# A change to a kernel

A Trainium2 kernel in raw Bass. Each change is traced through the code before it is run; then its result is given, and at the end why.

## The kernel

This version passes the check below. Parts that the changes do not touch are left out, as marked.

~~~python
from contextlib import ExitStack
import math
import numpy as np
import concourse.bass as bass
from concourse import mybir
ALU = mybir.AluOpType
ACT = mybir.ActivationFunctionType
F32 = mybir.dt.float32
F32R = mybir.dt.float32r
BF16 = mybir.dt.bfloat16
U16 = mybir.dt.uint16
AX_X = mybir.AxisListType.X
RMAX = bass.bass_isa.ReduceOp.max
P = 128
# ... lines 15 to 22 left out
class Chain:
    def __init__(self, engine, semaphore):
        self.engine, self.semaphore, self.count = engine, semaphore, 0
    def add(self, instruction):
        self.count += 1
        instruction.then_inc(self.semaphore, 1)
        return self.count
    def wait(self, count=None):
        self.engine.wait_ge(self.semaphore, self.count if count is None else count)
def build_program(nc, a, out):
    B, S, D = a["x"].shape
    NT, KT = S // P, D // P
    HEADS = a["L1_xattn_wq"].shape[0] // P
    G = a["L1_xattn_wk"].shape[0] // P
    HPG = HEADS // G
    UNITS = B * G
# ... lines 39 to 41 left out
    H3 = a["L1_ffn_router_w"].shape[0]
    DV3, DK3 = D // H3, D // 2 // H3
    T8 = B * NT
    main = ExitStack()
    with main:
# ... lines 47 to 60 left out
        mhalf = sb("mhalf", [P, 16])
# ... lines 62 to 119 left out
        def lb(name, shape, dt=F32):
            return sb(name, shape, dt, late)
        W3 = lb("W3", [P, KT, 3 * D])
        Wo = lb("Wo", [P, KT, D])
        rw = lb("rw", [P, D, 2])
        rwd = lb("rwd", [P, D])
        cs = lb("cs", [P, B, 2, DK3 // 2])
        st3 = lb("st3", [P, T8, 6])
        mv3 = lb("mv3", [P, T8, 2])
        ve3 = lb("ve3", [P, T8])
        pw3 = lb("pw3", [P, T8])
        h3 = lb("h3", [P, T8, D])
        hT = lb("hT", [P, KT, B, S])
        cv = lb("cv", [P, KT, B, S])
        v3 = lb("v3", [P, T8, D])
# ... lines 135 to 141 stand in the diff
        lm = lb("lm", [P, B, NT * H3])
        same = lb("same", [P, B, NT * H3])
        cnt = lb("cnt", [P, NT * H3])
        m3 = lb("m3", [P, B, NT * H3])
        r3 = lb("r3", [P, B, NT * H3])
        o3 = lb("o3", [P, T8, D])
        big = lb("big", [P, B * NT * D])
        bsq = lb("bsq", [P, T8, D])
        oT = lb("oT", [P, KT, B, S])
        fin = lb("fin", [P, T8, D])
        late.close()
        smooth_dram = nc.dram_tensor("smooth_inverse", (CAT,), F32, kind="Internal").ap()
        bank = [main.enter_context(nc.psum_tensor(f"bank{i}", [P, 512], F32)) for i in range(8)]
        QB, SB, OB, XB = bank[0:4], bank[4:6], bank[6], bank[7]
        XBb = XB[:].bitcast(BF16)
# ... lines 157 to 163 left out
        Ce, Cz = Cflat[:, 0:4 * NT * D // 2], Cflat[:, 4 * NT * D // 2:4 * NT * D]
        kern, Kabs, Kz, Kx = (Pt[:, i // 2, i % 2].rearrange("p (k f) -> p k f", k=KT) for i in range(4))
        kmax = Kx[:, 0]
        X2 = XB[:].rearrange("p (a n) -> p a n", a=2)
        pair = 2 * KT * (S + 1)
        y4f, e4f, z4f = (tmp[:, i:i + 2].rearrange("p a n -> p (a n)").bitcast(BF16)[:, 0:4 * KT * S] for i in (3, 5, 7))
        y4 = y4f.rearrange("p (j c n) -> p j c n", j=4, c=KT)
        xq4 = y4
        lnT = PX[:, :, 1:S + 1]
        xqb, xqT = (tmp[:, i].bitcast(BF16)[:, 0:NT * D].rearrange("p (a n) -> p a n", a=2) for i in (3, 4))
        ACT_NORMS, DVE_NORMS = (0, 1, 2, 3), (4, 5)
# ... lines 175 to 183 stand in the diff
            xq_ready xqT_done xqT_evac ffn_done ffn_read z_ready zT_done lnT_evac y4_ready xq4_ready xh_ready xl_ready
            kabs_ready kmax_ready kq_ready wT_done w_evac pT_done
            qkv_done v_ready var_ready pow_ready nb_ready norm_act tr_done qt_evac hi_ready smax_done max_ready
# ... lines 187 to 193 stand in the diff
            b, g = divmod(u, G)
            b += 1 + (g + 1) // G
            return (b, (g + 1) % G) if b < B else None
        @block.sync
        def _(sp):
# ... lines 199 to 203 left out
            def weights(g):
                if g:
                    sp.wait_ge(s["wT_done"], 4 * g)
                for w, r0, n, blk in (("wq", g * HPG * P, HPG, 0), ("wqx", g * HPG * P, HPG, 2), ("wk", g * P, 1, 4),
                                      ("wv", g * P, 1, 5), ("w_kv_x", g * P, 1, 6), ("w_kv_x", (G + g) * P, 1, 7)):
                    sp.dma_start(wst[:, blk:blk + n], a[f"L1_xattn_{w}"][r0:r0 + n * P, :].rearrange("(j p) d -> p j d", p=P)
# ... lines 210 to 212 left out
                for x in range(2):
                    c0 = (x * HEADS + g * HPG) * P
                    sp.dma_start(wpst[:, :, x, :], a["L1_xattn_wproj"][:, c0:c0 + HPG * P].rearrange("(o p) f -> p o f", p=P)
# ... lines 216 to 227 left out
            for u in range(UNITS):
# ... lines 229 to 239 left out
            sp.wait_ge(s["qkv_done"], 4 * UNITS)
            for n, c0 in (("Wq", 0), ("Wk", D // 2), ("Wv", D), ("Wg", 2 * D)):
                w = a[f"L1_ffn_{n}"]
                sp.dma_start(W3[:, :, c0:c0 + w.shape[1]], w.rearrange("(k p) f -> p k f", p=P)).then_inc(s["w3_loaded"], 16)
# ... lines 244 to 247 left out
            for l in range(B):
                sp.wait_ge(s["fin_ready"], l + 1)
                sp.dma_start(ov[:, l], fin[:, l * NT:(l + 1) * NT]).then_inc(s["out_stored"], 16)
            sp.wait_ge(s["out_stored"], 16 * B)
        @block.tensor
        def _(pe):
# ... lines 254 to 265 left out
            def prepare(b, step):
                if step == 0:
                    pe.wait_ge(s["h_ready"], b + 1)
                    if b == 0:
                        pe.wait_ge(s["consts_ready"], 1)
                        pe.wait_ge(s["rows_loaded"], 16)
                        nc.tensor.transpose(SB[0][:, 0:NROWS], vrow[:], ident[0:NROWS, 0:NROWS]).then_inc(s["rowsT_done"], 1)
# ... lines 273 to 308 left out
            def project(u):
# ... lines 310 to 314 left out
                for t in range(NT):
                    if u:
                        pe.wait_ge(s["max_ready"], 4 * u - 1 + t)
                    A_, B_ = QB[2 * t], QB[2 * t + 1]
# ... lines 319 to 333 left out
            def turn(u):
                pe.wait_ge(s["norm_dve"], NT * (u + 1))
                pe.wait_ge(s["norm_act"], NT * (u + 1))
                pe.wait_ge(s["v_ready"], 2 * (u + 1))
                for o, heads in ((QB[0], (0, 1)), (QB[1], (4, 5)), (QB[2], (2, 3))):
                    for j, h in enumerate(heads):
                        for t in range(NT):
                            last = nc.tensor.transpose(o[:, (j * NT + t) * P:(j * NT + t + 1) * P], Qn[:, t, h, :], ident[:])
                    last.then_inc(s["tr_done"], 1)
            def guard(u):
                for x in range(2):
                    pe.wait_ge(s["hi_ready"], 4 * u + 2 + 2 * x)
                    for t in range(NT):
                        o = GUARD_BANK[x][t]
                        for h in range(HPG):
                            last = nc.tensor.matmul(o[:, h * S:(h + 1) * S], QTh[:, x, h * S + t * P:h * S + (t + 1) * P],
                                                    KTh[:, x, :], start=True, stop=True)
                        last.then_inc(s["smax_done"], 1)
            def scores(u, x, t):
                n = 4 * u + 2 * x + t
                o = SB[n % 2]
                if n >= 2:
                    pe.wait_ge(s["exp_done"], n - 1)
                if t == 0:
                    pe.wait_ge(s["qt_evac"], 4 * (u + 1))
                    pe.wait_ge(s["diag_ready"], 2 * u + x + 1)
                nc.tensor.matmul(o[:], KTt[u % 2][:, x, t * P:(t + 1) * P], QT[u % 2][:, x, :], start=True, stop=False)
                nc.tensor.matmul(o[:], onesb[:], diag[u % 2][:, x].rearrange("p a b -> p (a b)"), start=False, stop=True
                                 ).then_inc(s["st_done"], 1)
            def weigh(u, x, t):
                n = 4 * u + 2 * x + t
                if n:
                    pe.wait_ge(s["o_evac"], n)
                pe.wait_ge(s["exp_done"], 4 * u + 2 * x + 2)
                for h in range(HPG):
                    for k in range(NT):
                        last = nc.tensor.matmul(OB[:, h * (P + 2):h * (P + 2) + P + 1],
                                                Pt[:, x, k, h * S + t * P:h * S + (t + 1) * P], V[u % 2][:, x, k, 0:P + 1],
                                                start=k == 0, stop=k == NT - 1)
                last.then_inc(s["pv_done"], 1)
            def turn_outputs(u):
                pe.wait_ge(s["cq_ready"], u + 1)
                x_free()
                c4 = Cb[:].rearrange("p (t x h c) -> p t x h c", t=NT, x=2, h=HPG)
                for x in range(2):
                    for h in range(HPG):
                        for t in range(NT):
                            j = (x * HPG + h) * NT + t
                            last = nc.tensor.transpose(XBb[:, j * P:(j + 1) * P], c4[:, t, x, h, :], identb[:])
                last.then_inc(s["cT2_done"], 1)
                x_reader.append((s["catT_evac"], u + 1))
            def project_out(b):
                x_free()
                pe.wait_ge(s["w_evac"], 6 * G)
                for t in range(NT):
                    for f in range(CAT // P):
                        last = nc.tensor.matmul(XB[:, t * D:(t + 1) * D], catT[:, f, t * P:(t + 1) * P], WP[:, f, :],
# ... lines 391 to 399 left out
                prepare(0, step)
            project(0)
            prepare(1, 0)
            turn(0)
# ... lines 404 to 427 stand in the diff
                    last.then_inc(s["proj3_done"], 1)
            def turn_outputs3(l):
                pe.wait_ge(s["o_ready"], l + 1)
                if l >= 2:
                    pe.wait_ge(s["oT_evac"], l - 1)
                for c in range(KT):
                    for t in range(NT):
                        last = nc.tensor.transpose(OT3B[l % 2][:, (c * NT + t) * P:(c * NT + t + 1) * P],
                                                   o3[:, l * NT + t, c * P:(c + 1) * P], ident[:])
                last.then_inc(s["oT_done"], 1)
            def project_out3(l):
                pe.wait_ge(s["oT_evac"], l + 1)
                if l >= 2:
                    pe.wait_ge(s["fin_ready"], l - 1)
                for t in range(NT):
                    for k in range(KT):
# ... lines 444 to 453 stand in the diff
                scores(u, 0, 1)
                weights(u + 2, (2,))
                scores(u, 1, 0)
                weights(u + 2, (3,))
                weigh(u, 0, 0)
# ... lines 459 to 484 stand in the diff
            for l in range(B):
                turn_outputs3(l)
                project_out3(l)
        @block.scalar
        def _(act):
            A = nc.scalar.activation
            def prepare_first(b, step):
                if step == 2:
# ... lines 493 to 496 left out
                    for c in range(KT):
                        last = A(A2[:, c], A2[:, c], ACT.Exp, bias=vc("L0_xattn_w", c))
                    last.then_inc(s["exp_ready"], 1)
                    act.wait_ge(s["diff_ready"], 3 * b + 2)
                    A(E2, E2, ACT.Exp).then_inc(s["exp_ready"], 1)
                    act.wait_ge(s["diff_ready"], 3 * b + 3)
                    A(Aw, Aw, ACT.Exp).then_inc(s["exp_ready"], 1)
                    act.wait_ge(s["ew_ready"], b + 1)
                    A(Ew, Ew, ACT.Exp).then_inc(s["exp_ready"], 1)
            def prepare(b, step):
                if step == 0:
                    if b == 0:
                        act.wait_ge(s["kern_loaded"], 16)
                        A(Kabs, kern, ACT.Abs).then_inc(s["kabs_ready"], 1)
                    act.wait_ge(s["kT_done"], b + 1)
                    A(Kk, X2, ACT.Copy).then_inc(s["k_evac"], 1)
                    act.wait_ge(s["cT_done"], b + 1)
                    A(vT[b % 2][:], X2, ACT.Copy).then_inc(s["v_evac"], 1)
                if step == 5:
                    act.wait_ge(s["xqT_done"], b + 1)
                    A(xqT, XBb[:, 0:KT * S].rearrange("p (k t) -> p k t", k=KT), ACT.Copy).then_inc(s["xqT_evac"], 1)
# ... lines 518 to 539 left out
            def weights(g, rounds):
                for n in rounds if g < G else ():
# ... lines 542 to 548 left out
                    A(o, X2, ACT.Copy).then_inc(s["w_evac"], 1)
            def exps(u, x, t):
                n = 4 * u + 2 * x + t
                act.wait_ge(s["st_done"], n + 1)
                if u:
                    act.wait_ge(s["pv_done"], 4 * (u - 1) + 2 * x + 2)
                A(Pt[:, x, t], SB[n % 2][:], ACT.Exp, scale=SCALE).then_inc(s["exp_done"], 1)
            def values(u, t):
                act.wait_ge(s["qkv_done"], 4 * u + 2 * t + 2)
                if u >= 2 and t == 0:
                    act.wait_ge(s["pv_done"], 4 * (u - 1))
                o = V[u % 2]
                A(o[:, 0, t, 0:P], QB[2 * t + 1][:, P:2 * P], ACT.Copy, scale=vc("L1_xattn_wv_scale"))
                A(o[:, 1, t, 0:P], QB[2 * t + 1][:, 3 * P:4 * P], ACT.Copy).then_inc(s["v_ready"], 1)
            def normalise(u, t):
                act.wait_ge(s["nb_ready"], NT * u + t + 1)
                for h in ACT_NORMS:
                    last = A(Qn[:, t, h, :], head(t, h), ACT.Identity, scale=rs[:, t, h:h + 1], bias=nb[:, t, h:h + 1])
                last.then_inc(s["norm_act"], 1)
            def evacuate(u, which=range(4)):
                jobs = ((1, QT[u % 2][:, 0, :], QB[0][:], "q"), (2, KTt[u % 2][:, 0, :], QB[1][:, 0:S], "k"),
                        (2, KTt[u % 2][:, 1, :], QB[1][:, S:2 * S], "kx"), (3, QT[u % 2][:, 1, :], QB[2][:], "qx"))
                for n, o, i, name in (jobs[j] for j in which):
                    act.wait_ge(s["tr_done"], 3 * u + n)
                    A(o, i, ACT.Identity, scale=vc(f"L1_xattn_{name}ln_w"), bias=vc(f"L1_xattn_{name}ln_b")
                      ).then_inc(s["qt_evac"], 1)
            def outputs(u):
                g = u % G
                act.wait_ge(s["cT2_done"], u + 1)
                if g == 0 and u:
                    act.wait_ge(s["proj_done"], u // G)
                A(catT[:].rearrange("p (x f) t -> p x f t", x=2)[:, :, g * HPG:(g + 1) * HPG, :].rearrange("p x f t -> p x (f t)"),
                  XBb.rearrange("p (x r) -> p x r", x=2), ACT.Copy).then_inc(s["catT_evac"], 1)
# ... lines 582 to 594 left out
            values(0, 0)
            values(0, 1)
            prepare(1, 0)
            normalise(0, 0)
            normalise(0, 1)
            evacuate(0)
            def turned3(l):
                act.wait_ge(s["h3T_done"], l + 1)
                A(hT[:, :, l, :], T3B[:].rearrange("p (k t) -> p k t", k=KT), ACT.Copy).then_inc(s["h3T_evac"], 1)
            def silu3(l):
                act.wait_ge(s["conv_ready"], l + 1)
# ... lines 606 to 612 stand in the diff
                A(g3[:, m, :], B_[:, 0:D], ACT.Silu).then_inc(s["qkv3_evac"], 1)
            def route3(l):
                act.wait_ge(s["dl_ready"], l + 1)
                A(cf[:, l], cf[:, l], ACT.Tanh, scale=0.5).then_inc(s["th_done"], 1)
            def squares3(l):
                act.wait_ge(s["sq_ready"], l + 1)
                A(rows3(bsq, l), rows3(o3, l), ACT.Square).then_inc(s["vs_ready"], 1)
# ... lines 620 to 680 stand in the diff
            gp = nc.gpsimd
            chain = Chain(pool, s["pool_chain"])
            chain.add(gp.memset(ident[:], 0.0))
            chain.add(gp.memset(onesb[:], 1.0))
            chain.wait(1)
            chain.add(gp.affine_select(out=ident[:], in_=ident[:], compare_op=ALU.not_equal, fill=1.0, base=0,
                                       pattern=[[-1, P]], channel_multiplier=1))
            chain.add(gp.memset(mhalf[:], -0.5))
            for i in range(2):
                chain.add(gp.memset(V[i][:, :, :, P:P + 1], 1.0))
            chain.add(gp.memset(OX[:, :, 0:1], NEG_INF))
            chain.add(gp.memset(PX[:, :, 0:1], 0.0))
            chain.add(gp.memset(QX[:, :, 0:1], 0.0))
            chain.wait()
            chain.add(gp.tensor_copy(identb[:], ident[:]))
            chain.wait()
            gp.memset(ve3[:], 0.0).then_inc(s["consts_ready"], 1) if False else gp.tensor_copy(pw[:, 0, 0:1], ident[:, 0:1]
                ).then_inc(s["consts_ready"], 1)
            def norm(b, n):
                pool.wait_ge(s["ln_var"], 3 * b + n + 1)
                gp.tensor_tensor(lnr[:, n, :], lnv[:, n, :], mhalf[:, 0:NT], ALU.pow).then_inc(s["ln_rstd"], 1)
            def prepare(b, step):
                if step == 0:
                    norm(b, 0)
                if step == 2:
                    pool.wait_ge(s["exp_ready"], 4 * b + 4)
                    pool.wait_ge(s["v_evac"], b + 1)
                    gp.tensor_tensor(No, E2, vT[b % 2][:], ALU.mult).then_inc(s["ev_ready"], 1)
                if step == 3:
                    pool.wait_ge(s["p_ready"], b + 1)
                    chain.add(gp.tensor_tensor(No, Ew, vT[b % 2][:], ALU.mult))
                    chain.wait()
                    pool.wait_ge(s["ap_ready"], b + 1)
                    gp.tensor_tensor(A2, A2, No, ALU.add).then_inc(s["num_ready"], 1)
                if step == 4:
                    norm(b, 1)
            def prepare_last(b, step):
                if step == 1:
                    o0, o1 = OX[:, :, 0:S], OX[:, :, 1:S + 1]
                    pool.wait_ge(s["wkv_o_ready"], b + 1)
                    gp.tensor_tensor(A2, o0, o1, ALU.subtract).then_inc(s["diff_ready"], 1)
                    pool.wait_ge(s["cT_done"], b + 1)
                    gp.tensor_tensor(E2, Kk, o1, ALU.subtract).then_inc(s["diff_ready"], 1)
                    pool.wait_ge(s["no_ready"], b + 1)
                    gp.tensor_tensor(Aw, o0, No, ALU.subtract).then_inc(s["diff_ready"], 1)
                    if b == 0:
                        pool.wait_ge(s["kmax_ready"], 1)
                        gp.partition_all_reduce(skb[:], kmax, P, RMAX).then_inc(s["kall_ready"], 1)
                if step == 6:
                    norm(b, 2)
            def powers(u):
                for t in range(NT):
                    pool.wait_ge(s["var_ready"], NT * u + t + 1)
                    gp.tensor_tensor(pw[:, t, :], ve[:, t, :], mhalf[:, 0:6], ALU.pow).then_inc(s["pow_ready"], 1)
            def diagonals(u, x):
                pool.wait_ge(s["max_ready"], 4 * u + 2 * x + 2)
                if u >= 2 and x == 0:
                    pool.wait_ge(s["st_done"], 4 * (u - 1))
                gp.tensor_tensor(diag[u % 2][:, x], identb[:].unsqueeze(1).to_broadcast([P, HPG * NT, P]),
                                 nm[u % 2][:, x].rearrange("p h t -> p (h t)").unsqueeze(2).to_broadcast([P, HPG * NT, P]),
                                 ALU.mult).then_inc(s["diag_ready"], 1)
            def smoothed(u, x):
# ... lines 743 to 748 left out
                gp.tensor_tensor(c4[:, :, x], Cn[:, :, x], ism[:, u % 2, x].unsqueeze(1).to_broadcast([P, NT, HPG * P]),
# ... lines 750 to 755 left out
            def power3(l0, l1, n):
                pool.wait_ge(s["ve3_ready"], n)
                gp.tensor_tensor(pw3[:, l0 * NT:l1 * NT], ve3[:, l0 * NT:l1 * NT], mhalf[:, 0:(l1 - l0) * NT], ALU.pow
                                 ).then_inc(s["pw3_ready"], 1)
            for u in range(UNITS):
# ... lines 761 to 763 left out
                diagonals(u, 1)
                if ahead(u):
                    prepare(*ahead(u))
                if u + 1 < UNITS:
# ... lines 768 to 774 stand in the diff
            inv_freq = (1.0 / np.float32(10000.0) ** (np.arange(0, DK3, 2, dtype=np.float32) / np.float32(DK3))).astype(np.float32)
# ... lines 776 to 789 stand in the diff
            ch = Chain(dve, s["dve_chain"])
            def link(ins):
                ch.add(ins)
                ch.wait()
            def ln_stats(b, n, eps_mul, eps_add):
                for t in range(NT):
                    ch.add(v.bn_stats(lnst[:, t, :], xs[:, b, t, :]))
                ch.wait()
                for t in range(NT):
                    ch.add(v.bn_aggr(lnm[:, n, t, :], lnst[:, t, :]))
                ch.wait()
                v.tensor_scalar(lnv[:, n, :], lnm[:, n, :, 1], eps_mul, eps_add, ALU.mult, ALU.add).then_inc(s["ln_var"], 1)
            def ln_apply(b, n, done):
                dve.wait_ge(s["ln_rstd"], 3 * b + n + 1)
                for t in range(NT):
                    last = v.tensor_scalar(hb[:, t, :], xs[:, b, t, :], lnm[:, n, t, 0:1], lnr[:, n, t:t + 1],
                                           ALU.subtract, ALU.mult)
# ... lines 807 to 809 left out
            def scale_of(amax, scale, inverse, n):
                link(v.tensor_scalar(inverse, amax, 0.0, None, ALU.is_equal))
                link(v.scalar_tensor_tensor(out=scale, in0=amax, scalar=1.0 / QMAX, in1=inverse, op0=ALU.mult, op1=ALU.add))
                link(v.reciprocal(inverse, scale))
            def prepare(b, step):
# ... lines 815 to 817 left out
                if step == 1:
                    if b == 0:
                        dve.wait_ge(s["consts_ready"], 1)
                        dve.wait_ge(s["rowsT_done"], 1)
                        v.tensor_copy(vec[:, 0:NROWS], SB[0][:, 0:NROWS]).then_inc(s["vec_ready"], 1)
# ... lines 823 to 830 left out
                    ch.wait()
# ... lines 832 to 838 left out
                if step == 3:
                    ch.add(v.tensor_tensor(E2, Aw, QX[:, :, 0:S], ALU.mult))
                    v.tensor_tensor(A2, Aw, PX[:, :, 0:S], ALU.mult).then_inc(s["ap_ready"], 1)
                    ch.wait()
# ... lines 843 to 861 left out
                if step == 7:
                    n = KT * S
                    for p in range(4) if b == 0 else ():
# ... lines 865 to 869 left out
                        v.tensor_tensor(f, z, e, ALU.subtract).then_inc(s["xq4_ready"], 1)
# ... lines 871 to 874 left out
            def constants():
# ... lines 876 to 884 left out
                v.reciprocal(smooth_inv[:], smooth[:]).then_inc(s["smooth_inverted"], 1)
# ... lines 886 to 900 left out
                ch.wait()
                v.tensor_tensor(ws2[:], wsc[:], wsc[:], ALU.mult).then_inc(s["inv_ready"], 1)
                dve.wait_ge(s["inv_ready"], 1)
            def prepare_next(b, step):
# ... lines 905 to 917 left out
                if step == 6:
                    for t in range(NT):
                        ch.add(v.tensor_scalar(hb[:, t, :], hb[:, t, :], 0.0, fq[:, 5, t:t + 1], ALU.max, ALU.mult))
                    ch.wait()
# ... lines 922 to 925 left out
                    ch.wait()
                    ln_stats(b, 2, 1.0 + EPS, EPS * EPS)
                if step == 7 and b:
                    n = KT * S
                    link(v.tensor_tensor(z4f, y4f, e4f, ALU.add))
                    for p in range(4):
                        js = slice(p * n, (p + 1) * n)
                        v.tensor_tensor(y4f[:, js], z4f[:, js], e4f[:, js], ALU.subtract).then_inc(s["xq4_ready"], 1)
            def prepare_late(b, step):
# ... lines 935 to 954 left out
                if step == 4:
                    for t in range(NT):
                        ch.add(v.tensor_scalar(hb[:, t, :], hb[:, t, :], fq[:, 2, t:t + 1], ROUND, ALU.mult, ALU.add))
                    ch.wait()
# ... lines 959 to 974 left out
            def stats(u, t):
# ... lines 976 to 981 left out
                ch.wait()
                for h in range(6):
                    ch.add(v.bn_aggr(mv[:, t, h, :], st6[:, t, h, :]))
                ch.wait()
                link(v.tensor_tensor(ve[:, t], mv[:, t, :, 1], ws2[:], ALU.mult))
                v.tensor_scalar(ve[:, t], ve[:, t], EPS, None, ALU.add).then_inc(s["var_ready"], 1)
            def normalise(u, t):
# ... lines 989 to 999 left out
            def halves(u):
                q, k = QT[u % 2], KTt[u % 2]
                if u:
                    dve.wait_ge(s["smax_done"], 4 * u)
                dve.wait_ge(s["qt_evac"], 4 * u + 1)
                v.tensor_copy(QTh[:, 0, :], q[:, 0, :]).then_inc(s["hi_ready"], 1)
                for x in range(2):
                    dve.wait_ge(s["qt_evac"], 4 * u + 2 + x)
                    v.tensor_copy(KTh[:, x, :], k[:, x, :]).then_inc(s["hi_ready"], 1)
                dve.wait_ge(s["qt_evac"], 4 * u + 4)
                v.tensor_copy(QTh[:, 1, :], q[:, 1, :]).then_inc(s["hi_ready"], 1)
            def maxima(u, which=(0, 1)):
                for x in which:
                    for t in range(NT):
                        dve.wait_ge(s["smax_done"], 4 * u + 2 * x + t + 1)
                        if u >= 2 and x == 0 and t == 0:
                            dve.wait_ge(s["diag_ready"], 2 * (u - 1))
                        o = GUARD_BANK[x][t]
                        v.tensor_reduce(nm[u % 2][:, x, :, t], o[:].rearrange("p (h t) -> p h t", h=HPG), AX_X, ALU.max,
                                        negate=True).then_inc(s["max_ready"], 1)
            def outputs(u, x, t):
                n = 4 * u + 2 * x + t
                dve.wait_ge(s["pv_done"], n + 1)
                if u and t == 0:
                    dve.wait_ge(s["cb_ready"], 2 * u)
                    if x == 0:
                        dve.wait_ge(s["cq_ready"], u)
                o = OB[:, 0:HPG * (P + 2)].rearrange("p (h c) -> p h c", h=HPG)
                link(v.reciprocal(ro[:, x, t, :], o[:, :, P]))
                v.tensor_tensor(Cn[:, t, x, :].rearrange("p (h c) -> p h c", h=HPG), o[:, :, 0:P],
                                ro[:, x, t, :].unsqueeze(2).to_broadcast([P, HPG, P]), ALU.mult).then_inc(s["o_evac"], 1)
            def quantise(u):
                dve.wait_ge(s["cb_ready"], 2 * (u + 1))
                link(v.tensor_scalar(Cb[:], Cb[:], FP8_MAX, -FP8_MAX, ALU.min, ALU.max))
                fp8_step(Cb[:], Ce)
            def quantise_rest(u):
                link(v.tensor_tensor(Cz, Cb[:], Ce, ALU.add))
                v.tensor_tensor(Cb[:], Cz, Ce, ALU.subtract).then_inc(s["cq_ready"], 1)
# ... lines 1038 to 1053 left out
            for t in range(NT):
                normalise(0, t)
            halves(0)
            maxima(0)
            n3 = NT * H3
            def stats3(l0, l1):
                dve.wait_ge(s["x3_ready"], l1)
                ms = range(l0 * NT, l1 * NT)
                for m in ms:
                    ch.add(v.bn_stats(st3[:, m, :], xs[:, m // NT, m % NT, :]))
                ch.wait()
                for m in ms:
                    ch.add(v.bn_aggr(mv3[:, m, :], st3[:, m, :]))
                ch.wait()
                v.tensor_scalar(ve3[:, l0 * NT:l1 * NT], mv3[:, l0 * NT:l1 * NT, 1], EPS, None, ALU.add).then_inc(s["ve3_ready"], 1)
            def normalise3(l0, l1, n):
                dve.wait_ge(s["pw3_ready"], n)
                for m in range(l0 * NT, l1 * NT):
                    last = v.tensor_scalar(h3[:, m, :], xs[:, m // NT, m % NT, :], mv3[:, m, 0:1], pw3[:, m:m + 1],
                                           ALU.subtract, ALU.mult)
                    if m % NT == NT - 1:
                        last.then_inc(s["h3_ready"], 1)
                    else:
                        ch.add(last)
            def convolve3(l):
                dve.wait_ge(s["h3T_evac"], l + 1)
# ... lines 1080 to 1084 left out
                        link(last)
                        last = v.scalar_tensor_tensor(out=o, in0=hT[:, c, l - 1, :], scalar=before, in1=o, op0=ALU.mult,
                                                      op1=ALU.add)
                    if c < KT - 1:
                        ch.add(last)
# ... lines 1090 to 1117 stand in the diff
                ch.add(v.tensor_tensor(pr.rearrange("p (m t c) -> p m t c", m=m, t=NT), k, q, ALU.mult))
                link(v.tensor_tensor(same[:, 0:m, :], sel[:, 0:m, :], sel[:, l:l + 1, :].to_broadcast([P, m, n3]), ALU.is_equal))
                ch.add(v.tensor_reduce(lm[:, 0:m, :], pr.rearrange("p (m n d) -> p m n d", m=m, d=DK3), AX_X, ALU.add))
                link(v.tensor_reduce(cnt[:], same[:, 0:m, :].rearrange("p m n -> p n m"), AX_X, ALU.add))
                dve.wait_ge(s["th_done"], l + 1)
                ch.add(v.reciprocal(cnt[:], cnt[:]))
                ch.add(v.tensor_scalar(cf[:, l], cf[:, l], 0.5, 0.5, ALU.mult, ALU.add))
                link(v.tensor_tensor(lm[:, 0:m, :], lm[:, 0:m, :], same[:, 0:m, :], ALU.mult))
                link(v.scalar_tensor_tensor(out=cnt[:], in0=cnt[:], scalar=float(DK3) ** -0.5, in1=cf[:, l], op0=ALU.mult,
                                            op1=ALU.mult))
                link(v.tensor_tensor(lm[:, 0:m, :], lm[:, 0:m, :], cnt[:].unsqueeze(1).to_broadcast([P, m, n3]), ALU.mult))
                pv = big[:, 0:m * NT * D]
                link(v.tensor_tensor(pv.rearrange("p (q d) -> p q d", d=DV3),
                                     v3[:, 0:m * NT, :].rearrange("p m (h d) -> p (m h) d", d=DV3),
                                     lm[:, 0:m, :].rearrange("p m n -> p (m n)").unsqueeze(2).to_broadcast([P, m * n3, DV3]),
# ... lines 1133 to 1140 stand in the diff
                v.tensor_tensor(heads(o3, l), heads(o3, l), m3[:, l].unsqueeze(2).to_broadcast([P, n3, DV3]), ALU.subtract
                                ).then_inc(s["sq_ready"], 1)
            def variance3(l):
                dve.wait_ge(s["vs_ready"], l + 1)
                dve.wait_ge(s["sq_ready"], l + 1)
# ... lines 1146 to 1178 stand in the diff
                    quantise_rest(u - 1)
# ... lines 1180 to 1235 stand in the diff
            finish3(B - 1)
_X = "L1_xattn_"
_INS = (["x", "ctx_2048", "L0_ffn_kernel", "L0_ffn_bias"] + [_X + n for n in ("wq", "wqx", "wk", "wv", "w_kv_x", "wproj", "proj_smooth")]
        + ["L1_ffn_" + n for n in ("Wq", "Wk", "Wv", "Wg", "router_w", "Wout")])
_VECTORS = (["L0_xattn_w", "L0_xattn_u"] + [_X + n for n in ("ln_w", "ln_b", "q_in_scale", "qx_in_scale", "k_in_scale", "v_in_scale")]
# ... lines 1241 to 1262 left out
~~~

## The check

Each version is built for the chip and then run in the instruction-level simulator with its race detector on. The run must end, and the outputs must be finite and agree with the reference within bounds. A version can fail by a data race, a semaphore race, a deadlock, NaN or inf, wrong values, a read of memory that it has not written, or a refusal by the build. The simulator fills memory that was never written with NaN and refuses most reads of bytes that still belong to an earlier tile. The race detector takes semaphore waits and drains, with what follows from them, as order. Queue order serves between TensorE's matmuls and transposes, except in the row-tile case below; on another engine it does not order a compute instruction's write after an earlier compute instruction's read, whatever the distance. It also counts as data races, when nothing orders them, two engines on one PSUM bank and 32-partition quadrant, reads included; two matmuls from different row tiles of one tiling mode into one bank and quadrant; and two Pool instructions in which different Q7 cores both read or both write the same 16 partitions, the cores being counted from each operand's start partition. A wait on an engine's compute instruction covers its earlier compute instructions. Most reads of SBUF or PSUM bytes last written under another tensor's name are refused, padding included.

## Change 1, to the kernel above

~~~diff
--- before.py
+++ after.py
@@ -135,7 +135,7 @@
         g3 = lb("g3", [P, T8, D])
         qk = lb("qk", [P, T8, 2, H3 * DK3])
         qkr = lb("qkr", [P, T8, 2, H3 * DK3])
-        rot = lb("rot", [P, 2, NT * 2 * H3 * DK3 // 2])
+        rot = lb("rot", [P, 4, NT * 2 * H3 * DK3 // 2])
         dl = lb("dl", [P, B, NT * H3])
         sel = lb("sel", [P, B, NT * H3])
         cf = lb("cf", [P, B, NT * H3])
@@ -175,9 +175,11 @@
         GUARD_BANK = ((QB[3], QB[0]), (QB[1], QB[2]))
         def head(t, h):
             return QB[2 * t][:, h * P:(h + 1) * P] if h < 4 else QB[2 * t + 1][:, (h - 4) * 2 * P:(h - 4) * 2 * P + P]
-        T3B, P3A, P3B, OT3B, OUT3B = QB[1], (QB[0], QB[2]), (QB[3], SB[0]), (QB[1], SB[1]), (OB, XB)
+        T3B, P3A, P3B, OT3B, OUT3B = QB[1], (QB[0], QB[2]), QB[3], (QB[1], SB[1]), (OB, XB)
         def rows3(buffer, l):
             return buffer[:, l * NT:(l + 1) * NT]
+        def heads(buffer, l):
+            return rows3(buffer, l).rearrange("p t (h d) -> p (t h) d", d=DV3)
         names = """consts_ready vecs_loaded x_loaded ctx_loaded kern_loaded bias_loaded smooth_loaded
             smooth_inverted smooth_stored ism0_loaded ism1_loaded x_rest_loaded wst_loaded wpst_loaded
             ln_var ln_rstd rows_loaded rowsT_done vec_ready sd_done h1_ready kall_ready inv_ready norm_dve h_ready kT_done k_evac cT_done v_evac wkv_o_ready no_ready ew_ready ev_ready p_ready ap_ready num_ready diff_ready exp_ready y_ready yT_done x1_ready
@@ -187,7 +189,7 @@
             diag_ready st_done exp_done pv_done o_evac cb_ready cq_ready cT2_done catT_evac proj_done x3_ready
             dve_chain act_chain pool_chain pe_chain
             w3_loaded rw_loaded ve3_ready pw3_ready h3_ready h3T_done h3T_evac conv_ready silu_ready proj3_done qkv3_evac
-            cs_ready dl_ready ed_ready sq_ready vs_ready sd_ready o_ready th_done head_rstd_ready oT_done oT_evac out_done fin_ready out_stored"""
+            cs_ready dl_ready ed_ready sq_ready vs_ready sd_ready o_ready th_done head_rstd_ready rotated oT_done oT_evac out_done fin_ready out_stored"""
         s = {n: sem(n) for n in names.split()}
         block = main.enter_context(nc.Block())
         def ahead(u):
@@ -404,24 +406,23 @@
             guard(0)
             def turn_inputs3(l):
                 pe.wait_ge(s["h3_ready"], l + 1)
-                if l:
-                    pe.wait_ge(s["h3T_evac"], l)
+                pe.wait_ge(*(s["h3T_evac"], l) if l else (s["max_ready"], 4 * UNITS))
                 for c in range(KT):
                     for t in range(NT):
                         last = nc.tensor.transpose(T3B[:, (c * NT + t) * P:(c * NT + t + 1) * P],
                                                    h3[:, l * NT + t, c * P:(c + 1) * P], ident[:])
                 last.then_inc(s["h3T_done"], 1)
-            def project3(l):
+            def project3(l, parts=range(NT)):
                 if l == 0:
                     pe.wait_ge(s["w3_loaded"], 80)
                 pe.wait_ge(s["silu_ready"], l + 1)
-                for t in range(NT):
+                for t in parts:
                     m = l * NT + t
-                    if m == 1:
-                        pe.wait_ge(s["exp_done"], 4 * UNITS)
                     if m >= 2:
-                        pe.wait_ge(s["qkv3_evac"], 3 * (m - 1))
-                    for o, c0, n in ((P3A[m % 2], 0, 2 * D), (P3B[m % 2], 2 * D, D)):
+                        pe.wait_ge(s["qkv3_evac"], 3 * (m - 2) + 2)
+                    for o, c0, n in ((P3A[m % 2], 0, 2 * D), (P3B, 2 * D, D)):
+                        if o is P3B and m:
+                            pe.wait_ge(s["qkv3_evac"], 3 * m)
                         for k in range(KT):
                             last = nc.tensor.matmul(o[:, 0:n], cv[:, k, l, t * P:(t + 1) * P], W3[:, k, c0:c0 + n],
                                                     start=k == 0, stop=k == KT - 1)
@@ -444,10 +445,9 @@
                         last = nc.tensor.matmul(OUT3B[l % 2][:, t * D:(t + 1) * D], oT[:, k, l, t * P:(t + 1) * P],
                                                 Wo[:, k, :], start=k == 0, stop=k == KT - 1)
                 last.then_inc(s["out_done"], 1)
-            for u in range(UNITS):
+            for u in range(UNITS - 1):
                 b, g = divmod(u, G)
-                if u + 1 < UNITS:
-                    project(u + 1)
+                project(u + 1)
                 weights(u + 2, (0,))
                 scores(u, 0, 0)
                 weights(u + 2, (1,))
@@ -459,26 +459,36 @@
                 weights(u + 2, (4,))
                 scores(u, 1, 1)
                 weights(u + 2, (5,))
-                if u + 1 < UNITS:
-                    turn(u + 1)
+                turn(u + 1)
                 if u >= 1:
                     turn_outputs(u - 1)
                 if ahead(u):
                     prepare(*ahead(u))
                 weigh(u, 0, 1)
-                if u + 1 < UNITS:
-                    guard(u + 1)
+                guard(u + 1)
                 weigh(u, 1, 0)
                 weigh(u, 1, 1)
                 if g == 0 and u:
                     project_out(b - 1)
-            for l in range(B - 1):
-                turn_inputs3(l)
-            project3(0)
-            turn_outputs(UNITS - 1)
+            u = UNITS - 1
+            turn_inputs3(0)
+            scores(u, 0, 0)
+            turn_inputs3(1)
+            scores(u, 0, 1)
+            turn_inputs3(2)
+            scores(u, 1, 0)
+            weigh(u, 0, 0)
+            scores(u, 1, 1)
+            turn_outputs(u - 1)
+            weigh(u, 0, 1)
+            weigh(u, 1, 0)
+            project3(0, (0,))
+            weigh(u, 1, 1)
+            project3(0, (1,))
+            project3(1)
+            turn_outputs(u)
             project_out(B - 1)
-            for l in range(1, B - 1):
-                project3(l)
+            project3(2)
             turn_inputs3(B - 1)
             project3(B - 1)
             x_free()
@@ -606,7 +616,7 @@
                 A(cv[:, :, l, :], cv[:, :, l, :], ACT.Silu).then_inc(s["silu_ready"], 1)
             def projected3(m):
                 act.wait_ge(s["proj3_done"], m + 1)
-                A_, B_ = P3A[m % 2], P3B[m % 2]
+                A_, B_ = P3A[m % 2], P3B
                 A(qk[:, m, 0, :], A_[:, 0:D // 2], ACT.Silu).then_inc(s["qkv3_evac"], 1)
                 A(qk[:, m, 1, :], A_[:, D // 2:D], ACT.Copy)
                 A(v3[:, m, :], A_[:, D:2 * D], ACT.Copy).then_inc(s["qkv3_evac"], 1)
@@ -620,61 +630,66 @@
             def turned_outputs3(l):
                 act.wait_ge(s["oT_done"], l + 1)
                 A(oT[:, :, l, :], OT3B[l % 2][:].rearrange("p (k t) -> p k t", k=KT), ACT.Copy).then_inc(s["oT_evac"], 1)
-            for u in range(UNITS):
+            for u in range(UNITS - 1):
                 if ahead(u):
                     prepare_first(*ahead(u))
-                if u + 1 < UNITS:
-                    values(u + 1, 0)
-                    values(u + 1, 1)
+                values(u + 1, 0)
+                values(u + 1, 1)
                 weights(u + 2, (0,))
                 exps(u, 0, 0)
                 weights(u + 2, (1,))
                 exps(u, 0, 1)
                 weights(u + 2, (2,))
-                if u + 1 < UNITS:
-                    normalise(u + 1, 0)
-                    normalise(u + 1, 1)
+                normalise(u + 1, 0)
+                normalise(u + 1, 1)
                 exps(u, 1, 0)
                 weights(u + 2, (3, 4, 5))
-                if u + 1 < UNITS:
-                    evacuate(u + 1, range(3))
+                evacuate(u + 1, range(3))
                 exps(u, 1, 1)
-                if u + 1 < UNITS:
-                    evacuate(u + 1, (3,))
+                evacuate(u + 1, (3,))
                 if u >= 1:
                     outputs(u - 1)
                 if ahead(u):
                     prepare(*ahead(u))
                     prepare_last(*ahead(u))
-            for l in range(B - 1):
-                turned3(l)
+            u = UNITS - 1
+            turned3(0)
+            exps(u, 0, 0)
+            turned3(1)
+            exps(u, 0, 1)
+            turned3(2)
+            exps(u, 1, 0)
+            exps(u, 1, 1)
             silu3(0)
+            silu3(1)
+            silu3(2)
+            outputs(u - 1)
             projected3(0)
             projected3(1)
-            outputs(UNITS - 1)
-            silu3(1)
-            silu3(2)
             projected3(2)
             projected3(3)
+            outputs(u)
             route3(0)
+            route3(1)
             projected3(4)
             projected3(5)
-            route3(1)
             turned3(B - 1)
+            squares3(0)
             silu3(B - 1)
-            squares3(0)
             projected3(6)
-            route3(2)
             projected3(7)
             squares3(1)
+            route3(2)
             squares3(2)
             route3(B - 1)
+            act.wait_ge(s["sd_ready"], B - 1)
+            A(r3[:, 0:B - 1], m3[:, 0:B - 1], ACT.Sqrt).then_inc(s["sd_done"], 1)
             turned_outputs3(0)
             turned_outputs3(1)
             squares3(B - 1)
-            turned_outputs3(2)
             act.wait_ge(s["sd_ready"], B)
             A(r3[:, B - 1], m3[:, B - 1], ACT.Sqrt).then_inc(s["sd_done"], 1)
+            turned_outputs3(2)
             turned_outputs3(B - 1)
         @block.gpsimd
         def _(pool):
@@ -768,7 +783,7 @@
                     powers(u + 1)
                 if ahead(u):
                     prepare_last(*ahead(u))
-                if u == UNITS - 1:
+                if u == UNITS - 2:
                     power3(0, B - 1, 1)
                 smoothed(u, 0)
             smoothed(UNITS - 1, 1)
@@ -776,14 +791,39 @@
             for l in range(B):
                 for j in range(DK3 // 2):
                     ang = np.float32(l) * inv_freq[j]
-                    gp.memset(cs[:, l, 0, j:j + 1], float(np.cos(ang)))
-                    last = gp.memset(cs[:, l, 1, j:j + 1], float(np.sin(ang)))
-            last.then_inc(s["cs_ready"], 1)
+                    chain.add(gp.memset(cs[:, l, 0, j:j + 1], float(np.cos(ang))))
+                    chain.add(gp.memset(cs[:, l, 1, j:j + 1], float(np.sin(ang))))
+            chain.wait()
+            def rotate3(l):
+                pool.wait_ge(s["qkv3_evac"], 3 * NT * (l + 1))
+                half = DK3 // 2
+                src = rows3(qk, l).rearrange("p t j (h d) -> p (t j h) d", d=DK3)
+                dst = rows3(qkr, l).rearrange("p t j (h d) -> p (t j h) d", d=DK3)
+                x1, x2 = src[:, :, 0:half], src[:, :, half:DK3]
+                cos, sin = (cs[:, l, j, :].unsqueeze(1).to_broadcast([P, NT * 2 * H3, half]) for j in range(2))
+                r0, r1, r2, r3_ = (rot[:, j].rearrange("p (w d) -> p w d", d=half) for j in range(4))
+                for o, x, y in ((r0, x1, cos), (r1, x2, sin), (r2, x2, cos), (r3_, x1, sin)):
+                    chain.add(gp.tensor_tensor(o, x, y, ALU.mult))
+                chain.wait(chain.count - 2)
+                chain.add(gp.tensor_tensor(dst[:, :, 0:half], r0, r1, ALU.subtract))
+                chain.wait(chain.count - 1)
+                gp.tensor_tensor(dst[:, :, half:DK3], r2, r3_, ALU.add).then_inc(s["rotated"], 1)
+                chain.wait()
+                pool.wait_ge(s["rotated"], l + 1)
+            def gate3(l):
+                if l == 0:
+                    pool.wait_ge(s["head_rstd_ready"], 1)
+                chain.add(gp.tensor_tensor(heads(o3, l), heads(o3, l),
+                                           r3[:, l].unsqueeze(2).to_broadcast([P, NT * H3, DV3]), ALU.mult))
+                chain.wait()
+                gp.tensor_tensor(rows3(o3, l), rows3(o3, l), rows3(g3, l), ALU.mult).then_inc(s["o_ready"], 1)
+            rotate3(0)
+            rotate3(1)
             power3(B - 1, B, 2)
+            rotate3(2)
+            rotate3(B - 1)
             for l in range(B - 1):
-                pool.wait_ge(s["sd_ready"], l + 1)
-                gp.tensor_tensor(r3[:, l], m3[:, l], mhalf[:, 0:1].to_broadcast([P, NT * H3]), ALU.pow
-                                 ).then_inc(s["head_rstd_ready"], 1)
+                gate3(l)
         @block.vector
         def _(dve):
             v = nc.vector
@@ -1090,28 +1130,16 @@
                 last.then_inc(s["conv_ready"], 1)
             def route3(l):
                 dve.wait_ge(s["qkv3_evac"], 3 * NT * (l + 1))
-                half = DK3 // 2
-                src = rows3(qk, l).rearrange("p t j (h d) -> p (t j h) d", d=DK3)
-                dst = rows3(qkr, l).rearrange("p t j (h d) -> p (t j h) d", d=DK3)
-                x1, x2 = src[:, :, 0:half], src[:, :, half:DK3]
-                cos, sin = (cs[:, l, j, :].unsqueeze(1).to_broadcast([P, 2 * n3, half]) for j in range(2))
-                r0, r1 = (rot[:, j].rearrange("p (w d) -> p w d", d=half) for j in range(2))
                 bt = big[:, 0:NT * D]
-                ch.add(v.tensor_tensor(bt.rearrange("p (m d) -> p m d", m=NT), rows3(v3, l),
-                                       rwd[:].unsqueeze(1).to_broadcast([P, NT, D]), ALU.mult))
-                ch.add(v.tensor_tensor(r0, x1, cos, ALU.mult))
-                ch.add(v.tensor_tensor(r1, x2, sin, ALU.mult))
-                ch.wait(ch.count - 2)
+                link(v.tensor_tensor(bt.rearrange("p (m d) -> p m d", m=NT), rows3(v3, l),
+                                     rwd[:].unsqueeze(1).to_broadcast([P, NT, D]), ALU.mult))
                 link(v.tensor_reduce(dl[:, l], bt.rearrange("p (n d) -> p n d", d=DV3), AX_X, ALU.add))
                 v.scalar_tensor_tensor(out=cf[:, l], in0=dl[:, l], scalar=-1.0, in1=dl[:, l], op0=ALU.mult, op1=ALU.max
                                        ).then_inc(s["dl_ready"], 1)
-                ch.add(v.tensor_scalar(sel[:, l], dl[:, l], 0.0, None, ALU.is_ge))
-                link(v.tensor_tensor(dst[:, :, 0:half], r0, r1, ALU.subtract))
-                ch.add(v.tensor_tensor(r0, x2, cos, ALU.mult))
-                link(v.tensor_tensor(r1, x1, sin, ALU.mult))
-                link(v.tensor_tensor(dst[:, :, half:DK3], r0, r1, ALU.add))
+                link(v.tensor_scalar(sel[:, l], dl[:, l], 0.0, None, ALU.is_ge))
             def attend3(l):
                 m = l + 1
+                dve.wait_ge(s["rotated"], l + 1)
                 q = rows3(qkr, l)[:, :, 0, :].unsqueeze(1).to_broadcast([P, m, NT, H3 * DK3])
                 k = qkr[:, 0:m * NT, 1, :].rearrange("p (m t) c -> p m t c", m=m)
                 pr = big[:, 0:m * NT * H3 * DK3]
@@ -1133,8 +1161,6 @@
                                      ALU.mult))
                 link(v.tensor_reduce(rows3(o3, l).rearrange("p t d -> p (t d)"), pv.rearrange("p (m e) -> p e m", m=m),
                                      AX_X, ALU.add))
-            def heads(buffer, l):
-                return rows3(buffer, l).rearrange("p t (h d) -> p (t h) d", d=DV3)
             def centre3(l):
                 link(v.tensor_reduce(m3[:, l], heads(o3, l), AX_X, ALU.add))
                 link(v.tensor_scalar(m3[:, l], m3[:, l], 1.0 / DV3, None, ALU.mult))
@@ -1146,33 +1172,28 @@
                 link(v.tensor_reduce(m3[:, l], heads(bsq, l), AX_X, ALU.add))
                 v.tensor_scalar(m3[:, l], m3[:, l], 1.0 / DV3, EPS, ALU.mult, ALU.add).then_inc(s["sd_ready"], 1)
             def gate3(l):
-                if l < B - 1:
-                    dve.wait_ge(s["head_rstd_ready"], l + 1)
-                else:
-                    dve.wait_ge(s["sd_done"], 1)
-                    link(v.reciprocal(r3[:, l], r3[:, l]))
+                dve.wait_ge(s["sd_done"], 2)
+                link(v.reciprocal(r3[:, l], r3[:, l]))
                 link(v.tensor_tensor(heads(o3, l), heads(o3, l), r3[:, l].unsqueeze(2).to_broadcast([P, n3, DV3]), ALU.mult))
                 v.tensor_tensor(rows3(o3, l), rows3(o3, l), rows3(g3, l), ALU.mult).then_inc(s["o_ready"], 1)
             def finish3(l):
                 dve.wait_ge(s["out_done"], l + 1)
                 v.tensor_tensor(rows3(fin, l), OUT3B[l % 2][:].rearrange("p (t d) -> p t d", t=NT), xs[:, l],
                                 ALU.add).then_inc(s["fin_ready"], 1)
-            for u in range(UNITS):
+            for u in range(UNITS - 1):
                 b, g = divmod(u, G)
                 if ahead(u):
                     prepare(*ahead(u))
                 if u >= 1:
                     quantise(u - 1)
-                if u + 1 < UNITS:
-                    for t in range(NT):
-                        stats(u + 1, t)
-                    normalise(u + 1, 0)
-                else:
-                    stats3(0, B - 1)
+                for t in range(NT):
+                    stats(u + 1, t)
+                normalise(u + 1, 0)
                 if ahead(u):
                     prepare_next(*ahead(u))
-                if u + 1 < UNITS:
-                    normalise(u + 1, 1)
+                if u == UNITS - 2:
+                    stats3(0, B - 1)
+                normalise(u + 1, 1)
                 if g == 1 and b:
                     residual(b - 1)
                 if u >= 1:
@@ -1180,56 +1201,57 @@
                 outputs(u, 0, 0)
                 if ahead(u):
                     prepare_late(*ahead(u))
-                if u + 1 < UNITS:
-                    halves(u + 1)
-                else:
-                    normalise3(0, B - 1, 1)
+                halves(u + 1)
                 outputs(u, 0, 1)
-                if u + 1 < UNITS:
-                    maxima(u + 1, (0,))
+                maxima(u + 1, (0,))
                 if ahead(u):
                     low_halves(*ahead(u), 0)
                 outputs(u, 1, 0)
-                if u + 1 < UNITS:
-                    maxima(u + 1, (1,))
+                maxima(u + 1, (1,))
                 if ahead(u):
                     low_halves(*ahead(u), 1)
+                if u == UNITS - 2:
+                    normalise3(0, B - 1, 1)
                 outputs(u, 1, 1)
                 if ahead(u):
                     low_halves(*ahead(u), 2)
                     low_halves(*ahead(u), 3)
+            u = UNITS - 1
+            quantise(u - 1)
+            convolve3(0)
+            convolve3(1)
+            convolve3(2)
+            quantise_rest(u - 1)
             dve.wait_ge(s["rw_loaded"], 16)
             ch.add(v.tensor_tensor(rwd[:], rw[:, :, 0], rw[:, :, 1], ALU.subtract))
-            convolve3(0)
-            quantise(UNITS - 1)
-            quantise_rest(UNITS - 1)
-            convolve3(1)
-            convolve3(2)
-            dve.wait_ge(s["cs_ready"], 1)
+            for x in range(2):
+                for t in range(NT):
+                    outputs(u, x, t)
+            quantise(u)
+            quantise_rest(u)
             route3(0)
+            route3(1)
             attend3(0)
             residual(B - 1)
             stats3(B - 1, B)
             centre3(0)
             normalise3(B - 1, B, 2)
-            route3(1)
+            attend3(1)
             convolve3(B - 1)
             variance3(0)
-            attend3(1)
             centre3(1)
             route3(2)
             attend3(2)
             variance3(1)
             centre3(2)
             route3(B - 1)
-            gate3(0)
             variance3(2)
-            gate3(1)
+            dve.wait_ge(s["sd_done"], 1)
+            v.reciprocal(r3[:, 0:B - 1], r3[:, 0:B - 1]).then_inc(s["head_rstd_ready"], 1)
             attend3(B - 1)
             centre3(B - 1)
-            gate3(2)
+            finish3(0)
             variance3(B - 1)
-            finish3(0)
             finish3(1)
             gate3(B - 1)
             finish3(2)
~~~

### Trace

1. Hunks in diff order.
 - `rot` grows from 2 to 4 slabs.
 - `P3B` becomes one bank, `QB[3]`. `heads` moves to build scope. Semaphore `rotated` is added.
 - `turn_inputs3(0)` waits `max_ready`. `project3` takes `parts`, drops its `exp_done` wait and gets new `qkv3_evac` thresholds.
 - The TensorE and ScalarE loops stop at UNITS-2, with the last unit written out among the layer-3 work.
 - ScalarE `projected3` reads the single `P3B`. One Sqrt over `r3[:, 0:B-1]` is added, incrementing `sd_done`.
 - Pool: `power3` moves to u = UNITS-2. `cs` memsets are chained. `rotate3` and `gate3` are new, and the pow for `r3` is removed.
 - VectorE: rotation leaves `route3`, and `attend3` waits `rotated`. `gate3` now waits `sd_done` 2 and is called only for B-1. `stats3` and `normalise3` move to u = UNITS-2, and the tail is reordered.

2. Sizes. `projected3(0)` to `(7)` give B·NT = 8. `XB` viewed as `t*D` with 512 columns gives NT = 2, D = 256, B = 4. Steps 0 to 7 passed through `(g + 1) % G` give G = 8, UNITS = 32. `ahead(30)` has b = 3, so b becomes 4 and it returns None; no preparation work is lost with the shortened loops. `rot` grows by 2·256·4 = 2 KiB per partition.

3. Banks of `project3`. m = 0 writes `QB[0]` and `QB[3]`, last read by `maxima(31)`. TensorE passed `max_ready` 128 in `turn_inputs3(0)`, which is all four maxima of unit 31. m = 1 writes `QB[2]`, closed by the same wait, and `QB[3]` after `qkv3_evac` 3. Each `projected3` makes three increments: q, then v (covering k), then g. m = 2 needs `QB[0]` free: 3·0+2 = 2, the v increment of m = 0. m = 7 needs 17 for `P3A` and 21 for `P3B`; both match. `SB[0]` is no longer used there, so the removed `exp_done` wait has nothing left to protect. `OT3B[1]` = `SB[1]`: `weigh(31, 1, 0)` waited `exp_done` 128.

4. Does the interleaved tail deadlock? `turn_inputs3(0)` needs `h3_ready` 1 from `normalise3` at u = 30, after `maxima(31, (1,))`. That needs `pw3_ready` 1 from Pool at u = 30 after `powers(31)`, and `ve3_ready` 1 from `stats3` before `normalise(31, 1)`. These run forward.
 `turn_outputs(30)` needs `cq_ready` 31, after `convolve3(2)`, which needs `turned3(2)`, placed after `exps(31, 0, 1)`. TensorE has already issued `scores(31, 0, 1)` and `turn_inputs3(2)`. `weigh(31, 1, 1)` follows `project3(0, (0,))`, which needs `silu3(0)`, which needs `conv_ready` 1 and stands behind the exps and `turned3(0)` to `turned3(2)`. `turn_outputs(31)` needs ScalarE `outputs(30)`, placed before `projected3(0)`. No cycle appears. Parts of `smoothed` and of the Pool loop are left out.

5. Later half of the tail. ScalarE `route3(1)` waits `dl_ready` 2, and VectorE runs `route3(1)` before `attend3(0)`. `turned3(3)` follows `normalise3(3,4,2)`, whose `pw3_ready` 2 comes after `rotate3(1)` with `qkv3_evac` 12. `attend3(2)` needs `th_done` 3, from ScalarE after `squares3(1)`, which needs `centre3(1)`, earlier on VectorE. The Sqrt waits `sd_ready` 3, and VectorE waits `sd_done` 1 after `variance3(2)`. All of these progress.

6. `rotate3`. With four products counted, `chain.wait(chain.count - 2)` covers r0 and r1. After the subtract is added, `chain.count - 1` covers all four. The closing `chain.wait()` and the `rotated` wait free `rot` for the next layer. All `cs` memsets precede under `chain.wait()`. Operands are SBUF, legal for Pool, and start at one partition. The consumer waits `rotated` l+1.

7. Pool `gate3`: inputs. `r3[:, 0:3]` is written by the Sqrt, then by the reciprocal that increments `head_rstd_ready`; Pool waits 1 once, which covers layers 0 to 2. ScalarE's squares read `o3` before `vs_ready`, and VectorE waits that before the reciprocal, so the overwrite is ordered. `g3` is covered by `qkv3_evac` 24 in `rotate3(3)`. The second multiply follows `chain.wait()`. Inputs are sound.

8. Pool `gate3`: output. It ends `.then_inc(s["o_ready"], 1)`, for l = 0, 1, 2. VectorE `gate3(B - 1)` also ends `.then_inc(s["o_ready"], 1)`. TensorE waits `pe.wait_ge(s["o_ready"], l + 1)`, a count that identifies layers only if increments arrive in layer order. Formerly all four came from VectorE; now two engines make them. Is VectorE's increment held behind Pool's third?
 - VectorE before `gate3(3)`: `finish3(0)` waits `out_done` 1 and `finish3(1)` waits `out_done` 2. `out_done` 2 follows `turn_outputs3(1)`, hence `o_ready` 2. This orders VectorE after Pool's gates 0 and 1.
 - `sd_done` 2 comes from ScalarE after `squares3(3)`, `sd_ready` 4 and `turned_outputs3(1)`. The last needs `oT_done` 2, again only `o_ready` 2.
 - `rotated` 4 in `attend3(3)` precedes every Pool gate.
 - `finish3(2)`, which would imply `o_ready` 3, comes after `gate3(3)`.
 So no wait places VectorE's increment after Pool's `gate3(2)`.

9. Consequence. When `turn_outputs3(2)` waits for 3, the count may be made by Pool 0, Pool 1 and either Pool 2 or VectorE 3. In the second case TensorE reads `o3` rows 4 and 5 while Pool may still be multiplying them. The Trainium skill (architecture page) says engines run in parallel and synchronize only through semaphores, so Pool's likely earlier finish is timing and not order. The wait for 4 needs all four and is sound; waits 1 and 2 precede VectorE's increment by the `out_done` chain.

10. Other shared counters. `sd_done` is ScalarE alone, `head_rstd_ready` VectorE alone, `rotated` Pool alone, `qkv3_evac` ScalarE alone. `sd_ready` comes from `variance3` only. The early write of `h3` at u = 30 follows `maxima(31)`; which earlier tensors share its bytes is left out.

11. Weighing. Values will probably come out right, since Pool's third gate has a head start over VectorE's chain through two `out_done` waits. The race detector looks at order, and `o_ready` ≥ 3 can be met by unordered increments of two engines. The related data race on `o3` layer 2 arises only if the count is made the wrong way, so the semaphore race is expected to be reported first.

Verdict before the run: it fails with a semaphore race (chance of passing: 7 in 100).

### Result

The version failed with a semaphore race.

~~~text
SemaphoreRace: DVE (I-10938) increments semaphore 202:o_ready from 3 to 4 and is not ordered after PE (I-4675)'s wait for it >= 3, which can be met by Pool (I-6958) (incremented it to 3) and also by this update: on hardware the wait may pass after either.
~~~

## Trying a fix

Step 8 found it: DVE I-10938 is VectorE's `gate3(B - 1)` increment, Pool I-6958 is Pool's `gate3(2)`, and PE I-4675 is `turn_outputs3(2)` waiting `o_ready` >= 3. VectorE's increment must follow Pool's third; a wait before its last multiply supplies that.

~~~diff
--- before.py
+++ after.py
@@ -1176,4 +1176,5 @@
                 link(v.reciprocal(r3[:, l], r3[:, l]))
                 link(v.tensor_tensor(heads(o3, l), heads(o3, l), r3[:, l].unsqueeze(2).to_broadcast([P, n3, DV3]), ALU.mult))
+                dve.wait_ge(s["o_ready"], l)
                 v.tensor_tensor(rows3(o3, l), rows3(o3, l), rows3(g3, l), ALU.mult).then_inc(s["o_ready"], 1)
             def finish3(l):
~~~

VectorE calls `gate3` only with l = 3, so it waits for three increments, all from Pool, before making the fourth. That fourth is then ordered after those TensorE counts at 3. Pool's gates need only `head_rstd_ready` 1, issued earlier on VectorE, so no cycle arises. No space is added. The remaining risk is a second fault after the point where the failed run stopped, such as in the last output stages. Chance of passing: 92 in 100.

The patched version passed the check.

The pass confirms that VectorE's wait for three counts, all made by Pool, removes the reported race without a deadlock; the patched version was not run on a chip. The patch cures the fault. It gives up the overlap of VectorE's last multiply with Pool's third gate. "Pool's gates need only `head_rstd_ready` 1" omits that they also stand behind `rotate3(B - 1)`; `attend3(B - 1)` had already waited for `rotated` 4.

## Why change 1 failed

The rule, stated by the message, is that a wait must not be meetable by different unordered increments. An increment that the wait did not count is safe when it follows the wait, or the increments that the wait counted. Before the change VectorE made all four in layer order, so its own program order protected these lines.

A chip is exposed too: had VectorE's increment come third, TensorE could transpose `o3` rows 4 and 5 while Pool still gated them.

The trace in hindsight. Step 8 decided it, and step 9 names the exact wait, for 3. Recounted: `max_ready` 128, `exp_done` 128, thresholds 17 and 21, `qkv3_evac` 12 and 24 all hold.

G = 8 in step 2 is inferred from the step numbers, as the shapes are not printed. Step 4 left parts of `smoothed` and the Pool loop open, and step 10 the earlier tensors under `h3`. The patched version keeps all of those lines and passes, so they hold in the simulator. The possible data race on `o3` layer 2 shares the cause: in the patched version a count of 3 includes Pool's third gate.

To carry over. When part of a loop's work moves to another engine, list every engine that increments each shared counter. For each intermediate count that is waited for, check that every increment the wait does not count is ordered after that wait or after the increments it counts; here the chain stopped one layer short.
